# A change to a kernel

A Trainium2 kernel in Tile. Each change is traced through the code before it is run; then its result is given, and at the end why.

## The kernel

This version passes the check below. Parts that the changes do not touch are left out, as marked.

~~~python
from contextlib import ExitStack
import concourse.bass as bass
import concourse.tile as tile
from concourse import mybir
from concourse.bass import ds
from concourse.masks import make_identity
from concourse._compat import with_exitstack
F32 = mybir.dt.float32
BF16 = mybir.dt.bfloat16
I32 = mybir.dt.int32
AF = mybir.ActivationFunctionType
OP = mybir.AluOpType
AX = mybir.AxisListType
DVE = mybir.EngineType.DVE
PSUM = bass.MemoryType.PSUM
DRAM = bass.MemoryType.DRAM
P = 128
# ... lines 18 to 22 left out
CC = P * TC
NL = CC // P
WC = 144
WS = 32
CAP = 32
GS = 5
J = 6
SLACK = 64
NOWHERE = 99.0
@with_exitstack
def gnn_kernel(ctx, tc, x, src, dst, ea, ew, W1, b1, W2, b2, fcw, fcrw, attn, loopw, out):
    nc = tc.nc
    N, D = x.shape
    E = src.shape[0]
    assert D == P
    NB = -(-N // P)
    NP = max(N + WC, NB * P)
# ... lines 40 to 45 left out
    CF, crem = divmod(E, CC)
    assert crem % TC == 0 and 0 < crem
    NC = CF + 1
    assert 9 <= NC <= 64
    batches, c0 = [], 0
# ... lines 51 to 54 left out
    NT = len(batches)
    GP = N // P // 4
    BP = 4 * GP
    HB = BP // 2
    G = GP + GS
    F = 5
    NF = G * F + GS
    firsts = [min(max(c * CC * N // E, 0), N - 1) for c in range(NC)]
    lows = [max(f - SLACK, 0) for f in firsts]
    highs = [min(f + SLACK, N - 1) for f in firsts]
    NK = max(min(h + WC - 1, N - 1) // P - l // P + 1 for l, h in zip(lows, highs))
    NK = min(NK, NB)
    blos = [min(l // P, NB - NK) for l in lows]
    const = ctx.enter_context(tc.tile_pool(name="const", bufs=1))
    dram = ctx.enter_context(tc.tile_pool(name="dram", bufs=1, space=DRAM))
    keep = ctx.enter_context(tc.tile_pool(name="keep", bufs=1))
    g1 = dram.tile([N, D], F32, name="g1")
    g2 = dram.tile([N, D], F32, name="g2")
    x1d = dram.tile([N, D], F32, name="x1d")
    zd = dram.tile([N, D], F32, name="zd")
    asd_d = dram.tile([NB * P, 2], F32, name="asd_d")
    md = dram.tile([NB * P, 1], F32, name="md")
    masks = dram.tile([NC, P, GP * P], BF16, name="masks")
# ... lines 78 to 108 left out
    before = const.tile([P, P], F32, name="before")
    behind = const.tile([P, P], F32, name="behind")
    for to in (before, behind):
# ... lines 112 to 137 left out
    swt = keep.tile([P, NC, G], F32, name="swt")
# ... lines 139 to 150 left out
    same = keep.tile([P, NT, P + 1], BF16, name="same")
    last = keep.tile([P, NT, P], BF16, name="last")
# ... lines 153 to 157 left out
    def load_rows(eng, to, of):
        cut = CF // 16 * 16
        body = of[0 : CF * CC].rearrange("(s c) -> s c", c=CC)
        if cut:
            eng.dma_start(to[0:cut, :], body[0:cut, :])
        if cut < CF:
            eng.dma_start(to[cut:CF, :], body[cut:CF, :])
        eng.dma_start(to[CF:NC, 0:crem], of[None, CF * CC : E])
        eng.dma_start(to[CF:NC, crem:CC, None], of[None, E - 1 : E, None].to_broadcast([1, CC - crem, 1]))
    def store_blocks(eng, table, of, b0, n):
        b1_ = min(b0 + n, NB)
        full = min(b1_, NB - 1)
        if full > b0:
            eng.dma_start(table[b0 * P : full * P, :].rearrange("(b p) f -> p b f", p=P), of[:, : full - b0, :])
        if b1_ == NB:
            eng.dma_start(table[(NB - 1) * P : N, :], of[:tail, NB - 1 - b0, :])
    def load_blocks(to, of):
        full = (NB - 1) * P
        nc.scalar.dma_start(to[:, : NB - 1, :], of[0:full, :].rearrange("(b p) f -> p b f", p=P))
        nc.scalar.dma_start(to[:tail, NB - 1, :], of[full:N, :])
    def by_partition(pool, put, cut):
        for t0 in range(0, TC, 8):
# ... lines 180 to 182 left out
            put(slice(t0, t0 + 8), ps[:, :, :NC].rearrange("p t c -> p c t"))
# ... lines 184 to 189 left out
    def cbase_of(c):
        return nc.values_load(cbase_r[0:1, c : c + 1], engines=[DVE], min_val=lows[c], max_val=highs[c],
                              skip_runtime_bounds_check_because=safe)
    def load_some(eng, to, of, b0, n):
        full = min(b0 + n, NB - 1)
        if full > b0:
            eng.dma_start(to[:, : full - b0, :], of[b0 * P : full * P, :].rearrange("(b p) f -> p b f", p=P))
        if b0 + n >= NB:
            eng.dma_start(to[:tail, NB - 1 - b0, :], of[(NB - 1) * P : N, :])
    def transpose_blocks(pool, to, of, first=0, count=NB):
        for b0 in range(first, min(first + count, NB), 4):
# ... lines 201 to 204 left out
            n = sum(nb for _, nb in some)
            nc.scalar.copy(to[:, b0 * P : b0 * P + n], ps[:, :n])
    def invert(deg, pool, ps_pool):
# ... lines 208 to 210 left out
        nc.vector.tensor_scalar(dinv, pos, -1.0, 1.0, op0=OP.mult, op1=OP.add)
# ... lines 212 to 217 left out
        nc.vector.tensor_scalar(fix, fix, -0.5, 1.5, op0=OP.mult, op1=OP.add)
        nc.vector.tensor_mul(dinv, dinv, fix)
        nc.vector.tensor_mul(dinv, dinv, pos)
        ps = ps_pool.tile([NB, P], F32, name="mm")
# ... lines 222 to 225 left out
    def by_dinv(acc, b0, n, pool):
        w = min(n * P, N - b0 * P)
# ... lines 228 to 232 left out
    def scaled(acc, pool):
        rows = [by_dinv(acc, b0, 4, pool) for b0 in range(0, NB, 4)]
        for r in rows:
            next(r)
            next(r, None)
    def split_parts(to, of, pool, eng=nc.gpsimd):
        left = pool.tile([P, 4, D], F32, name="low", bufs=2)[:, : to.shape[1]]
# ... lines 240 to 243 left out
    def table_of(inT, w, table, hot, acc, pool, wp, beside=None):
        nc.vector.memset(acc[:, N:], 0.0)
        for b0 in range(0, NB, 4):
            some = blocks[b0 : b0 + 4]
            ps = pool.tile([P, 4, D], F32, name="mm")
            st = wp.tile([P, 4, D], F32, name="rows", bufs=2)
# ... lines 250 to 253 left out
            if hot is not None and b0 < BP:
                split_parts(hot[:, b0 : b0 + 4], st, wp)
# ... lines 256 to 258 left out
            n = sum(nb for _, nb in some)
            nc.scalar.copy(acc[:, b0 * P : b0 * P + n], ps[:, :n])
            if beside:
                beside()
# ... lines 263 to 281 left out
    def whole(some, b0):
        n = sum(nb == P for _, nb in some)
        return [(P, slice(0, n))] * (n > 0) + [(some[-1][1], slice(n, n + 1))] * (n < len(some))
    def x1_of(acc, b0, n, xp, pool, to_hot):
        some = blocks[b0 : b0 + n]
        w = sum(nb for _, nb in some)
        at = slice(b0 * P, b0 * P + w)
        xt = xp.tile([P, 4, D], F32, name="xt")
        load_some(nc.sync, xt, x, b0, n)
        scale = by_dinv(acc, b0, n, xp)
        next(scale)
        yield
        next(scale, None)
        nc.scalar.activation(acc[:, at], acc[:, at], AF.Sigmoid, bias=cols[:, 1:2])
        yield
        ps = pool.tile([P, 4, D], F32, name="mm")
# ... lines 298 to 302 left out
        yield from normed(xt, some, b0, xp)
        store_blocks(nc.sync, x1d, xt, b0, n)
        yield
        x1T = xp.tile([P, 512], F32, name="x1T")
        ps = pool.tile([P, 512], F32, name="mm")
# ... lines 308 to 311 left out
        st = xp.tile([P, 4, D], F32, name="zrows")
# ... lines 313 to 322 left out
        store_blocks(nc.sync, zd, st, b0, n)
        yield
        ps = pool.tile([P, 512], F32, name="mm")
        nc.tensor.matmul(ps[:, :w], wfl, x1T[:, :w], start=True, stop=True)
        nc.scalar.copy(acc[:, at], ps[:, :w])
        if to_hot and b0 < BP:
            m = min(n, BP - b0)
            part = xp.tile([P, 4, 3, D], BF16, name="part", bufs=1)
            nc.scalar.copy(part[:, :m, 0, :], st[:, :m])
            yield
            left = xp.tile([P, 4, D], F32, name="low")[:, :m]
            nc.vector.tensor_sub(left, st[:, :m], part[:, :m, 0, :])
            nc.vector.tensor_copy(part[:, :m, 1, :], left)
            nc.vector.tensor_sub(part[:, :m, 2, :], left, part[:, :m, 1, :])
            nc.sync.dma_start(hz[:, b0 : b0 + m], part[:, :m])
    def out_of(sum_x, sum_r, b0, n, xp, pool, tag):
        some = blocks[b0 : b0 + n]
        fin = xp.tile([P, 4, D], F32, name="fin", bufs=1)
        load_some(nc.sync, fin, x1d, b0, n)
        yield
        agg = pool.tile([P, 4, D], F32, name="agg", tag=tag)
        for b, nb in some:
# ... lines 345 to 350 stand in the diff
        yield from normed(fin, some, b0, xp)
        store_blocks(nc.sync, out, fin, b0, n)
    class Pieces:
        def __init__(self, start):
            self.ahead = [(min((b0 + n) * P, N), start(b0, n)) for b0, n in groups]
            self.at = None
            next(self.ahead[0][1])
        def go(self, low, steps):
            while steps > 0:
                if self.at is None:
                    if not self.ahead or self.ahead[0][0] > low:
                        return
                    self.at = self.ahead.pop(0)[1]
                    if self.ahead:
                        next(self.ahead[0][1])
                if next(self.at, self) is self:
                    self.at = None
                steps -= 1
    def node_masks(c, wp):
        wm = wp.tile([P, G, WC], F32, name="wm")
        nc.vector.tensor_tensor(wm, iota[:, None, :WC].to_broadcast([P, G, WC]),
                                sdst[:, c, :, None].to_broadcast([P, G, WC]), op=OP.is_equal)
        return wm
    def pick(c, mask, hot, table, ps_g, wp, gots=4, fars=12, between=None):
        rows = []
        if between:
            wm = node_masks(c, wp)
        for g0 in range(0, GP, 4):
            n = min(4, GP - g0)
            ps = ps_g.tile([P, 4, D], F32, name="g")
            for g in range(n):
                for k in range(3):
                    for q in range(4):
                        nc.tensor.matmul(ps[32 * q : 32 * q + 32, g, :],
                                         mask[:, (g0 + g) * P + 32 * q : (g0 + g) * P + 32 * q + 32],
                                         hot[:, 4 * (g0 + g) + q, k, :], start=k == 0, stop=k == 2)
            got = wp.tile([P, 4, D], F32, name="got", bufs=gots)
            for g in range(n):
                nc.scalar.activation(got[:, g, :], ps[:, g, :], AF.Copy, scale=swt[:, c, g0 + g : g0 + g + 1])
            rows += [got[:, g, :] for g in range(n)]
            if between:
                between(g0 // 4)
        for g in range(GS):
            got = wp.tile([P, D], F32, name="far", bufs=fars)
            nc.gpsimd.indirect_dma_start(
                out=got, out_offset=None, in_=table[:, :],
                in_offset=bass.IndirectOffsetOnAxis(ap=sidx[:, c, g : g + 1], axis=0))
            rows.append(got)
        if not between:
            wm = node_masks(c, wp)
        return c, rows, wm
    def weigh(held):
        c, rows, wm = held
        for g in range(GP, G):
            nc.scalar.activation(wm[:, g, :], wm[:, g, :], AF.Copy, scale=swt[:, c, g : g + 1])
    PARTS = -(-GP // 4)
    def scattering(held, ps_w, count=PARTS):
        c, rows, wm = held
        ps = ps_w.tile([P, WC], F32, name="win")
        for g in range(G):
            nc.tensor.matmul(ps, rows[g], wm[:, g, :], start=g == 0, stop=g == G - 1)
            if (g + 1) * count // G > g * count // G:
                yield ps
    def scatter(held, ps_w):
        return next(scattering(held, ps_w, 1))
    def add_in(acc, c, ps):
        at = cbase_of(c)
        nc.vector.tensor_add(acc[:, ds(at, WC)], acc[:, ds(at, WC)], ps)
    rightA = ctx.enter_context(ExitStack())
    accp1 = rightA.enter_context(tc.tile_pool(name="accp1", bufs=1, side="right"))
    edges = ctx.enter_context(ExitStack())
    ed = edges.enter_context(tc.tile_pool(name="ed", bufs=1, side="right"))
# ... lines 423 to 426 left out
    rec = ed.tile([P, NC, TC, F], BF16, name="rec")
    v3 = ed.tile([P, NC, J, 3], BF16, name="v3")
    bpj = ed.tile([P, NC], F32, name="bpj")
    with tc.tile_pool(name="prep", bufs=1) as prep, tc.tile_pool(name="ps_p", bufs=3, space=PSUM) as ps_mm, \
            tc.tile_pool(name="ps_s", bufs=2, space=PSUM) as ps_sm:
        dst_i = prep.tile([NC, CC], I32, name="dst_i")
        src_i = prep.tile([NC, CC], I32, name="src_i")
        ew_f = prep.tile([NC, CC], F32, name="ew_f")
# ... lines 435 to 440 left out
        for to, of in ((w1, W1), (w2, W2), (wf, fcw), (wfr, fcrw), (wl, loopw)):
# ... lines 442 to 445 left out
        dst_f = prep.tile([NC, CC], F32, name="dst_f")
        nc.vector.tensor_copy(dst_f, dst_i)
        src_f = prep.tile([NC, CC], F32, name="src_f")
        nc.gpsimd.tensor_copy(src_f, src_i)
        nc.vector.tensor_tensor(dst_i[:, : CC - 1], dst_f[:, : CC - 1], dst_f[:, 1:], op=OP.is_gt)
        nc.vector.tensor_reduce(odd[:NC, 0:1], dst_i[:, : CC - 1], AX.X, OP.max)
        ends = prep.tile([NC, 2], F32, name="ends")
        nc.vector.tensor_reduce(ends[:, 0:1], dst_f, AX.X, OP.min)
        nc.vector.tensor_reduce(ends[:, 1:2], dst_f, AX.X, OP.max)
# ... lines 455 to 463 left out
        for c in range(NC):
            nc.gpsimd.memset(lim[:, 0, c : c + 1], float(lows[c]))
# ... lines 466 to 474 left out
        nc.vector.tensor_reduce(odd[0:1, 1:2], bad.rearrange("o k c -> o (k c)"), AX.X, OP.max)
# ... lines 476 to 488 left out
        nc.vector.tensor_scalar(pw, pad, -1.0, 1.0, op0=OP.mult, op1=OP.add)
# ... lines 490 to 494 left out
        nc.vector.tensor_reduce(odd[:, 5:6], dl.rearrange("p c t -> p (c t)"), AX.X, OP.max)
        nc.vector.tensor_scalar(odd[:, 5:6], odd[:, 5:6], float(J), None, op0=OP.is_ge)
        nc.vector.tensor_copy(dlb, dl)
        nc.vector.tensor_scalar_add(bpj, relc[:, :, 0], float(J))
        v = prep.tile([P, NC, J], F32, name="v")
        eq = prep.tile([P, NC, TC], F32, name="eq")
        for j in range(J):
            nc.vector.scalar_tensor_tensor(eq, dl, float(j), wts, op0=OP.is_equal, op1=OP.mult)
            nc.vector.tensor_reduce(v[:, :, j], eq, AX.X, OP.add)
# ... lines 504 to 508 left out
        nc.vector.tensor_copy(rec[:, :, :, 0], k_i)
        nc.gpsimd.tensor_copy(rec[:, :, :, 1], relc)
# ... lines 511 to 517 left out
        for to in (blk, grp):
            nc.vector.tensor_scalar(to[:, NC - 1, :], to[:, NC - 1, :], p99[:, 0:1], None, op0=OP.add)
        parts(lambda k: rec[:, :, :, 2 + k], wts, nc.gpsimd)
        d_i = prep.tile([P, NC], I32, name="d_i")
        d_f = prep.tile([P, NC], F32, name="d_f")
        nc.vector.tensor_tensor(d_i, relc[:, :, 0], bb[:, 0, :], op=OP.add)
        nc.vector.tensor_scalar(d_i, d_i, 7, None, op0=OP.arith_shift_right)
        nc.vector.tensor_tensor(d_f, d_i, bb[:, 1, :], op=OP.subtract)
        nc.vector.tensor_tensor(oh5, iota[:, None, :NK].to_broadcast([P, NC, NK]),
                                d_f[:, :, None].to_broadcast([P, NC, NK]), op=OP.is_equal)
        ps = ps_mm.tile([P, 4, D], F32, name="mm")
# ... lines 529 to 532 left out
        for k, to in enumerate((wfT[:, :D], wfrT, wfl, ar_row)):
# ... lines 534 to 538 left out
    hot = hotp.enter_context(tc.tile_pool(name="hot", bufs=1)).tile([P, BP, 3, D], BF16, name="hot")
# ... lines 540 to 543 left out
    sp = sorting.enter_context(tc.tile_pool(name="sort", bufs=2))
    ps_r = sorting.enter_context(tc.tile_pool(name="ps_r", bufs=1, space=PSUM))
    ps_c = sorting.enter_context(tc.tile_pool(name="ps_c", bufs=1, space=PSUM))
# ... lines 547 to 549 left out
    def sort():
        for c0 in range(0, NC, BATCH):
            cs = range(c0, min(c0 + BATCH, NC))
            n = len(cs)
            some = slice(c0, c0 + n)
            rank = sp.tile([P, BATCH, TC], F32, name="rank")
            for c in cs:
# ... lines 557 to 566 left out
                for h in range(2):
                    ks = slice(h * HB, h * HB + HB)
                    full = ps[:, h, : HB * TC].rearrange("p (k t) -> p k t", t=TC)
# ... lines 570 to 595 left out
            pre = ps_c.tile([P, 2, BATCH], F32, name="rec")
# ... lines 597 to 613 left out
            slots = sp.tile([P, BATCH, NF], F32, name="slots")
            for c in cs:
                ohm = sp.tile([P, P, TC], BF16, name="ohm")
# ... lines 617 to 620 left out
                put = sp.tile([P, TC, NF], BF16, name="put")
# ... lines 622 to 626 left out
                ps = ps_c.tile([P, NF], F32, name="rec")
                for t in range(TC):
                    nc.tensor.matmul(ps, ohm[:, :, t], put[:, t, :], start=t == 0, stop=t == TC - 1)
                nc.scalar.copy(slots[:, c - c0, :], ps)
                yield
            field = slots[:, :n, : G * F].rearrange("p c (g f) -> p c g f", f=F)
            sr = sp.tile([P, BATCH * GP], BF16, name="sr")
            nc.vector.tensor_copy(sr[:, : n * GP].rearrange("p (c g) -> p c g", g=GP), field[:, :, :GP, 0])
            ps = ps_c.tile([BATCH * GP, P], F32, name="rec")
            nc.tensor.matmul(ps[: n * GP, :], sr[:, : n * GP], identb, start=True, stop=True)
            srT = sp.tile([BATCH * GP, P], BF16, name="srT")
            nc.vector.tensor_copy(srT[: n * GP, :], ps[: n * GP, :])
            nc.sync.dma_start(srd[some, :].rearrange("c (g s) -> (c g) s", s=P), srT[: n * GP, :])
            nc.vector.tensor_copy(sdst[:, some, :], field[:, :, :, 1])
            nc.vector.tensor_add(swt[:, some, :], field[:, :, :, 2], field[:, :, :, 3])
            nc.vector.tensor_add(swt[:, some, :], swt[:, some, :], field[:, :, :, 4])
            nc.vector.scalar_tensor_tensor(sidx[:, some, :], slots[:, :n, G * F :], float(P), field[:, :, GP:, 0],
                                           op0=OP.mult, op1=OP.add)
            yield
    done = [0]
    work = sort()
    def sort_to(steps):
        while done[0] < steps:
            done[0] += 1
            next(work)
# ... lines 652 to 654 left out
    with tc.tile_pool(name="xs0", bufs=1) as xp, tc.tile_pool(name="ps_d", bufs=3, space=PSUM) as ps_mm, \
            tc.tile_pool(name="ps_dw", bufs=2, space=PSUM) as ps_w:
        xT = xp.tile([P, NP], F32, name="xT")
        for b0 in range(0, NB, 8):
            xs0 = xp.tile([P, 8, D], F32, name="xs0", bufs=3)
# ... lines 660 to 663 left out
        for c in range(NC):
            m = xp.tile([P, WJ], BF16, name="dm", bufs=3)
            nc.vector.tensor_scalar(m, iotab, bpj[:, c : c + 1], None, op0=OP.is_equal)
            ps = ps_w.tile([3, WC], F32, name="win")
            for j in range(J):
                nc.tensor.matmul(ps, v3[:, c, j, :], m[:, J - j : J - j + WC], start=j == 0, stop=j == J - 1)
            at = cbase_of(c)
            nc.vector.tensor_add(deg3[:, ds(at, WC)], deg3[:, ds(at, WC)], ps)
            sort_to(steps_to(0) * (c + 1) // NC)
        deg = xp.tile([P, NB], F32, name="deg")
        nc.vector.memset(deg, 1.0)
        ps = ps_w.tile([P, NB], F32, name="win")
# ... lines 676 to 679 left out
        invert(deg, xp, ps_mm)
        table_of(xT, w1, g1, hot, acc1, ps_mm, xp, lambda: sort_to(min(done[0] + 1, steps_to(NC - 1))))
    with tc.tile_pool(name="conv", bufs=2) as wp, tc.tile_pool(name="ps_g", bufs=3, space=PSUM) as ps_g, \
            tc.tile_pool(name="ps_w", bufs=2, space=PSUM) as ps_w:
        rows_in = {}
        def slot_rows(c):
            if c < NC:
                rows_in[c] = wp.tile([P, GP * P], BF16, name="mask", bufs=4)
                nc.sync.dma_start(rows_in[c], srd[c : c + 1, :].to_broadcast([P, GP * P]))
        def slot_masks(c):
            mask = rows_in.pop(c)
            nc.vector.tensor_scalar(mask, mask, iotap, None, op0=OP.is_equal)
            nc.sync.dma_start(masks[c], mask)
            return mask
        start, total = done[0], steps_to(NC - 1)
# ... lines 695 to 697 left out
        mask, held, win = slot_masks(0), None, None
        for c in range(NC):
            to = min(total, start + -(-(total - start) * (c + 1) // max(NC - BATCH, 1)))
            to = max(to, steps_to(min(c + 2, NC - 1)))
            sort_to((done[0] + to + 1) // 2)
            if win is not None:
                add_in(acc1, c - 2, win)
            new = pick(c, mask, hot, g1, ps_g, wp, 6, 12)
            sort_to(to)
            slot_rows(c + 2)
            if c + 1 < NC:
                mask = slot_masks(c + 1)
            if held is not None:
                weigh(held)
                win = scatter(held, ps_w)
            held = new
        add_in(acc1, NC - 2, win)
        weigh(held)
        add_in(acc1, NC - 1, scatter(held, ps_w))
    sorting.close()
    edges.close()
    with tc.tile_pool(name="rows1", bufs=4) as xp:
        scaled(acc1, xp)
# ... lines 721 to 723 left out
    acc2 = leftB.enter_context(tc.tile_pool(name="accp2", bufs=1)).tile([P, NP], F32, name="acc2")
    with tc.tile_pool(name="tab2", bufs=2) as wp, tc.tile_pool(name="ps_t", bufs=3, space=PSUM) as ps_mm:
        table_of(acc1, w2, g2, hot, acc2, ps_mm, wp)
    rightA.close()
    with tc.tile_pool(name="conv2", bufs=2) as wp, tc.tile_pool(name="arp", bufs=2) as ap_, \
            tc.tile_pool(name="rows2", bufs=1) as rp, tc.tile_pool(name="x1p", bufs=2) as xp, \
            tc.tile_pool(name="ps_g2", bufs=4, space=PSUM) as ps_g, \
            tc.tile_pool(name="ps_w2", bufs=2, space=PSUM) as ps_w, tc.tile_pool(name="ps_m2", bufs=2, space=PSUM) as ps_mm:
        def row_work():
            h_i = rp.tile([P, NT, P + 2], I32, name="h_i", tag="i")
            nc.gpsimd.memset(h_i, -1)
            for b, (c0, n) in enumerate(batches):
                at = lambda r: (c0 * NL + r - 1) * P - 1
                rows = [r for r in range(n * NL + 2) if at(r) >= 0 and at(r) + P + 2 <= E]
                r0, m = rows[0], len(rows)
                nc.sync.dma_start(h_i[r0 : r0 + m, b, :], bass.AP(tensor=dst.tensor, offset=dst.offset + at(r0), ap=[[P, m], [1, P + 2]]))
                if b == 0:
                    nc.sync.dma_start(h_i[1:2, b, 1:], dst[None, 0 : P + 1])
                if b == NT - 1:
                    for r in range(r0 + m, n * NL + 2):
                        if at(r) < E:
                            nc.sync.dma_start(h_i[r : r + 1, b, : E - at(r)], dst[None, at(r) : E])
            yield
            h_f = rp.tile([P, NT, P + 2], F32, name="h_f", tag="f")
# ... lines 748 to 750 left out
            nc.vector.tensor_scalar(last, same[:, :, 1:], -1.0, 1.0, op0=OP.mult, op1=OP.add)
            filled = rp.tile([P, NT], F32, name="filled")
            nc.vector.tensor_reduce(filled, same[:, :, 1:P], AX.X, OP.min)
            nc.vector.tensor_reduce(odd[:, 3:4], filled, AX.X, OP.max)
            yield
            d_i = rp.tile([NC, CC], I32, name="d_i", tag="i")
            load_rows(nc.sync, d_i, dst)
            yield
            d_f = rp.tile([NC, CC], F32, name="d_f", tag="f")
# ... lines 760 to 776 left out
            nc.vector.tensor_reduce(odd[:NC, 2:3], d_f, AX.X, OP.max)
            nc.vector.tensor_scalar(odd[:NC, 2:3], odd[:NC, 2:3], float(WS), None, op0=OP.is_ge)
# ... lines 779 to 781 left out
            for s in range(NL // 2):
                q = s % 4
                nc.tensor.matmul(ps[WS * q : WS * q + WS, s // 4, :NC], offc[:, s : s + 1].to_broadcast([NC, WS]),
                                 ident[:NC, :NC], start=True, stop=True)
            nc.vector.tensor_scalar(place, ps[:, :, :NC], iotaq, None, op0=OP.add)
            yield
            s_i = rp.tile([NC, CC], I32, name="s_i", tag="i")
# ... lines 789 to 791 left out
            s_b = rp.tile([NC, CC], BF16, name="s_b")
# ... lines 793 to 795 left out
            s_j = rp.tile([NC, CC], I32, name="s_j", tag="i")
# ... lines 797 to 803 left out
        def edge_dots(c, et):
            n = P if c < CF else crem // TC
            nc.vector.tensor_mul(et[:n], et[:n], ar_row[:n, None, :].to_broadcast([n, TC, D]))
            nc.vector.tensor_reduce(dots[:n, c, :], et[:n], AX.X, OP.add)
        nc.gpsimd.memset(asd, 0.0)
        pieces = Pieces(lambda b0, n: x1_of(acc2, b0, n, xp, ps_mm, True))
        held = None
        slots_of, ets = {}, {}
        def load_chunk(c):
            if c < NC:
                slots_of[c] = wp.tile([P, GP * P], BF16, name="mask", bufs=3)
                nc.sync.dma_start(slots_of[c], masks[c])
                n = P if c < CF else crem // TC
                ets[c] = ap_.tile([P, TC, D], F32, name="et")
                nc.sync.dma_start(ets[c][:n], ea[c * CC : c * CC + n * TC, :].rearrange("(p t) f -> p t f", t=TC))
        with tc.manual_schedule():
            load_chunk(0)
            for c in range(NC):
                ready = lows[max(c - 1, 0)]
# ... lines 823 to 841 stand in the diff
            weigh(held)
            add_in(acc2, NC - 1, scatter(held, ps_w))
            pieces.go(N, 999)
        nc.sync.dma_start(asd_d[:, :].rearrange("(b p) k -> p b k", p=P), asd)
        nc.vector.memset(adp, 0.0)
        left = rp.tile([P, 2, NB], F32, name="left")
        nc.vector.tensor_copy(left, asd.rearrange("p b k -> p k b"))
        parts(lambda k: adp[:, :, k, :NB], left, nc.vector)
    right_r = ctx.enter_context(ExitStack())
    sum_r = right_r.enter_context(tc.tile_pool(name="sumr", bufs=1, side="right")).tile([P, NP], F32, name="sum_r")
# ... lines 852 to 860 stand in the diff
        nc.sync.dma_start(adgd[None, 0:P], zero)
        nc.sync.dma_start(adgd[None, (NC * NL + 1) * P :], zero)
        a_d = lp.tile([P, 3, J, NB], BF16, name="a_d", bufs=1)
        for j in range(J):
            ps = ps_c.tile([P, 3, NB], F32, name="rec")
            nc.tensor.matmul(ps, wide[:, P + j : 2 * P + j], adp[:, 1, :, :NB], start=True, stop=j == 0)
            if j:
                nc.tensor.matmul(ps, wide[:, j : P + j], adp[:, 1, :, 1:], start=False, stop=True)
            nc.scalar.copy(a_d[:, :, j, :], ps)
        rks = {}
        HC = CC // 2
        def sources(i):
            if i < 2 * NC:
                rks[i] = lp.tile([P, HC], BF16, name="rk", bufs=3)
                nc.sync.dma_start(rks[i], srow[i // 2, None, i % 2 * HC : (i % 2 + 1) * HC].to_broadcast([P, HC]))
        def ends(c0, n):
            dk = lp.tile([P, 4 * P], BF16, name="dk", bufs=1)
# ... lines 878 to 884 stand in the diff
                    nc.tensor.matmul(ps[:, c], dk[:, c * P : (c + 1) * P], a_d[:, k, :, lo : lo + NK], start=k == 0, stop=k == 2)
            yield
            got = lp.tile([P, 4, J, NK], F32, name="got", bufs=1)
            near = lp.tile([P, 4, J], F32, name="near", bufs=1)
            adg = lp.tile([P, 4, TC], F32, name="adg")
            one = lp.tile([P, 4, TC], F32, name="one", bufs=1)
            nc.vector.tensor_tensor(got[:, :n], ps[:, :n], oh5[:, c0 : c0 + n, None, :].to_broadcast([P, n, J, NK]), op=OP.mult)
            nc.vector.tensor_reduce(near[:, :n, :], got[:, :n], AX.X, OP.add)
            for j in range(J):
                to = one if j else adg
                nc.vector.scalar_tensor_tensor(to[:, :n], dlb[:, c0 : c0 + n, :], float(j),
                                               near[:, :n, j : j + 1].to_broadcast([P, n, TC]), op0=OP.is_equal, op1=OP.mult)
                nc.vector.tensor_add(adg[:, :n], one[:, :n] if j else dots[:, c0 : c0 + n, :], adg[:, :n])
            nc.sync.dma_start(adgd[P + c0 * CC : P + (c0 + n) * CC].rearrange("(c p t) -> p c t", p=P, t=TC), adg[:, :n])
        def starts(c):
            for h in range(2):
                of = slice(h * NL // 2, (h + 1) * NL // 2)
                sources(2 * c + h + 2)
                mk = rks.pop(2 * c + h)
                nc.vector.tensor_scalar(mk, mk, iotap, None, op0=OP.is_equal)
# ... lines 905 to 910 stand in the diff
                        nc.tensor.matmul(ps[:, s, :], mk[:, s * P : (s + 1) * P], adp[:, 0, k, :NB], start=k == 0, stop=k == 2)
                yield
                sel = lp.tile([P, NL // 2, NB], F32, name="sel", bufs=1)
                nc.vector.tensor_mul(sel, ps, ohb.rearrange("p b s -> p s b"))
                nc.vector.tensor_reduce(asr[:, 1 + c * NL + of.start : 1 + c * NL + of.stop], sel, AX.X, OP.add)
        ready = {}
        def softmax(b):
            c0, n = batches[b]
# ... lines 919 to 925 stand in the diff
            part_ = lp.tile([P, P], F32, name="part", bufs=1)
            full_ = lp.tile([P, P], F32, name="full", bufs=1)
            bias_ = lp.tile([P, P], F32, name="bias", bufs=1)
            sm_ = lp.tile([P, 4], F32, name="sm")
            e, part, full, bias, sm = (t[:R] for t in (e_, part_, full_, bias_, sm_))
            first, go, end = same[:R, b, :P], same[:R, b, 1:], last[:R, b, :]
# ... lines 932 to 938 stand in the diff
                nc.vector.tensor_copy(sm[:, k : k + 1], ps[:R])
# ... lines 940 to 951 stand in the diff
            nc.vector.tensor_tensor_scan(part, bias, e, sm[:, 0:1], op0=OP.add, op1=OP.max)
            yield from spread(part, 1)
            nc.vector.tensor_sub(e, e, full)
# ... lines 955 to 960 stand in the diff
            nc.vector.tensor_tensor_scan(part, first, e, sm[:, 2:3], op0=OP.mult, op1=OP.add)
            yield from spread(part, 3)
            nc.vector.tensor_scalar_max(full, full, 1.0)
# ... lines 964 to 970 stand in the diff
            yield
            aw = lp.tile([P, MB * NL], F32, name="aw")
            nc.scalar.copy(aw[:, : n * NL], ps[:, 1 : R - 1])
            al3 = lp.tile([P, MB, TC, 3], BF16, name="al3")
            parts(lambda k: al3[:, :n, :, k], al[:, :n, :], nc.vector)
            ready[b] = al3, aw.rearrange("p (c s) -> p c s", s=NL)
        def scores():
            for b, (c0, n) in enumerate(batches):
                c0, c1 = c0 + (b > 0), min(c0 + n, NC - 1)
                for c in range(c0, c1 + 1, 4):
                    yield from ends(c, min(4, c1 + 1 - c))
                for c in range(c0, c1 + 1):
# ... lines 983 to 998 stand in the diff
            nc.vector.tensor_tensor(ohg, iotab[:, None, :G].to_broadcast([P, TC, G]),
                                    pg[:, c, :, None].to_broadcast([P, TC, G]), op=OP.is_equal)
# ... lines 1001 to 1022 stand in the diff
            nc.vector.tensor_mul(ms, ms, aw[:, i, :, None].to_broadcast([P, NL, WS]))
# ... lines 1024 to 1029 stand in the diff
                    for q in range(4):
# ... lines 1031 to 1037 stand in the diff
            if ng:
# ... lines 1039 to 1084 stand in the diff
    SG = max(k for k in range(1, P + 1) if E % k == 0)
    with tc.tile_pool(name="slow", bufs=1) as sl, tc.tile_pool(name="ps_o", bufs=2, space=PSUM) as ps_mm, \
            tc.tile_pool(name="ps_y2", bufs=1, space=PSUM) as ps_m2:
        nc.vector.tensor_reduce(odd[:, 6:7], spilled, AX.X, OP.max)
        nc.vector.tensor_scalar(odd[:, 6:7], odd[:, 6:7], float(GS * P), None, op0=OP.is_gt)
        nc.vector.tensor_reduce(odd[:, 7:8], odd[:, 0:7], AX.X, OP.max)
        ps = ps_mm.tile([1, P], F32, name="mm")
        nc.tensor.transpose(ps, odd[:, 7:8], ident)
        any_ = sl.tile([1, 1], F32, name="any_")
        nc.vector.tensor_reduce(any_, ps, AX.X, OP.max)
# ... lines 1095 to 1100 left out
        def over_edges(table, acc):
            with tc.For_i(0, E, SG) as e:
                d_i = column(dst, e, I32, "d_i")
                w_e = column(ew, e, F32, "w_e")
                if table is None:
# ... lines 1106 to 1113 left out
                with tc.For_i(0, NB * P, P) as at:
# ... lines 1115 to 1118 left out
                    nc.vector.tensor_add(acc[:, ds(at, P)], acc[:, ds(at, P)], ps)
                    nc.vector.tensor_scalar_sub(d_f, d_f, float(P))
        def scores(e, with_max):
# ... lines 1122 to 1126 left out
            for k, i in enumerate((s_i, d_i)):
# ... lines 1128 to 1134 left out
            nc.vector.tensor_reduce(sc, pr, AX.X, OP.add)
# ... lines 1136 to 1148 left out
            nc.gpsimd.indirect_dma_start(out=zr, out_offset=None, in_=zd[:, :],
                                         in_offset=bass.IndirectOffsetOnAxis(ap=s_i, axis=0))
            return d_f, zr, er, sc
        with tc.If(slow > 0):
            own = sl.tile([P, NP], F32, name="own_s")
            sum_x = sl.tile([P, NP], F32, name="sum_x")
            sum_r = sl.tile([P, NP], F32, name="sum_rs")
# ... lines 1156 to 1175 left out
            table_of(sum_x, w2, g2, None, own, ps_mm, sl)
            over_edges(g2, own)
            for b0 in range(0, NB, 4):
                for _ in x1_of(own, b0, 4, sl, ps_mm, False):
# ... lines 1180 to 1183 left out
            with tc.For_i(0, E, SG) as e:
                d_f, _, _, sc = scores(e, False)
                with tc.For_i(0, NB, 1) as b:
# ... lines 1187 to 1193 left out
                    nc.vector.tensor_reduce(top1, ps, AX.X, OP.max)
# ... lines 1195 to 1198 left out
            nc.vector.memset(sum_r, 0.0)
            nc.vector.memset(den, 0.0)
            with tc.For_i(0, E, SG) as e:
                d_f, zr, er, sc = scores(e, True)
                with tc.For_i(0, NB * P, P) as at:
                    m = sl.tile([SG, P], F32, name="m")
                    nc.vector.tensor_scalar(m, iota[:SG, :P], d_f[:, 0:1], sc[:, 0:1], op0=OP.is_equal, op1=OP.mult)
                    for to, of in ((sum_x, zr), (sum_r, er), (den, ones)):
                        ps = ps_m2.tile([P, P], F32, name="mm2")
                        nc.tensor.matmul(ps, of[:SG, :], m, start=True, stop=True)
                        nc.vector.tensor_add(to[:, ds(at, P)], to[:, ds(at, P)], ps)
# ... lines 1210 to 1212 left out
            for to in (sum_x, sum_r):
                nc.vector.tensor_mul(to, to, den)
            nc.vector.tensor_add(sum_x, sum_x, own)
            for b0 in range(0, NB, 4):
                for _ in out_of(sum_x, sum_r, b0, 4, sl, ps_m2, "mm2"):
# ... lines 1218 to 1220 left out
def kernel(**inputs):
# ... lines 1222 to 1226 left out
    for name in _INS:
        a = _np.ascontiguousarray(inputs[name])
        arrays[f"in_{name}_dram"] = a
        args.append(nc.dram_tensor(f"in_{name}_dram", a.shape, mybir.dt.from_np(a.dtype), kind="ExternalInput").ap())
# ... lines 1231 to 1235 left out
~~~

## The check

Each version is built for the chip and then run in the instruction-level simulator with its race detector on. The run must end, and the outputs must be finite and agree with the reference within bounds. A version can fail by a data race, a semaphore race, a deadlock, NaN or inf, wrong values, a read of memory that it has not written, or a refusal by the build. The simulator fills memory that was never written with NaN and refuses most reads of bytes that still belong to an earlier tile. Tile gives a tile its slot at its first write; tiles of one tag take their slots in the order in which the code first writes them, while other ready work may be reordered; a deadlock over slots is found when the kernel is built.

## Change 1, to the kernel above

~~~diff
--- before.py
+++ after.py
@@ -345,6 +345,7 @@
             of = slice(b * P, b * P + nb)
             nc.tensor.matmul(agg[:nb, b - b0, :], sum_r[:, of], wfrT, start=True, stop=False)
             nc.tensor.matmul(agg[:nb, b - b0, :], sum_x[:, of], ident, start=False, stop=True)
+        yield
         for p, k in whole(some, b0):
             nc.vector.scalar_tensor_tensor(fin[:p, k, :], agg[:p, k, :], 0.0, fin[:p, k, :], op0=OP.max, op1=OP.add)
         yield
@@ -823,19 +824,15 @@
                 load_chunk(c + 1)
                 if held is not None:
                     weigh(held)
-                    adding = scattering(held, ps_w)
-                wins = []
-                def between(i):
-                    if held is not None:
-                        wins.append(next(adding))
-                    if i == PARTS // 2:
-                        pieces.go(ready, 1)
-                new = pick(c, slots_of.pop(c), hot, g2, ps_g, wp, 6, between=between)
+                new = pick(c, slots_of.pop(c), hot, g2, ps_g, wp, 6)
+                pieces.go(ready, 1)
+                if held is not None:
+                    win = scatter(held, ps_w)
                 edge_dots(c, ets.pop(c))
                 next(rows_of, None)
                 pieces.go(ready, 1)
                 if held is not None:
-                    add_in(acc2, c - 1, wins[-1])
+                    add_in(acc2, c - 1, win)
                 held = new
             for _ in rows_of:
                 pass
@@ -852,9 +849,9 @@
     nc.gpsimd.memset(sum_r, 0.0)
     with tc.tile_pool(name="look", bufs=2) as lp, tc.tile_pool(name="conv3", bufs=2) as wp, \
             tc.tile_pool(name="mov", bufs=2) as mp, tc.tile_pool(name="outp", bufs=2) as xp, \
-            tc.tile_pool(name="ps_g3", bufs=3, space=PSUM) as ps_g, tc.tile_pool(name="ps_w3", bufs=1, space=PSUM) as ps_w, \
+            tc.tile_pool(name="ps_g3", bufs=2, space=PSUM) as ps_g, tc.tile_pool(name="ps_w3", bufs=1, space=PSUM) as ps_w, \
             tc.tile_pool(name="ps_r3", bufs=1, space=PSUM) as ps_r, tc.tile_pool(name="ps_k3", bufs=1, space=PSUM) as ps_k, \
-            tc.tile_pool(name="ps_c3", bufs=2, space=PSUM) as ps_c:
+            tc.tile_pool(name="ps_s3", bufs=1, space=PSUM) as ps_s, tc.tile_pool(name="ps_c3", bufs=2, space=PSUM) as ps_c:
         MB = max(n for _, n in batches)
         zero = lp.tile([1, P], F32, name="zero", bufs=1)
         nc.vector.memset(zero, 0.0)
@@ -878,7 +875,8 @@
             nc.sync.dma_start(dk[:, : n * P], drow[c0 : c0 + n, :].rearrange("(o c) p -> o (c p)", o=1).to_broadcast([P, n * P]))
             yield
             nc.vector.tensor_scalar(dk[:, : n * P], dk[:, : n * P], iotap, None, op0=OP.is_equal)
-            ps = ps_c.tile([P, 4, J, NK], F32, name="rec")
+            yield
+            ps = ps_s.tile([P, 4, J, NK], F32, name="rec")
             for c in range(n):
                 lo = blos[c0 + c]
                 for k in range(3):
@@ -905,6 +903,7 @@
                 ohb = lp.tile([P, NB, NL // 2], BF16, name="ohb")
                 nc.vector.tensor_tensor(ohb, iota_t[:, :NB, : NL // 2], blks[:, c, None, of].to_broadcast([P, NB, NL // 2]),
                                         op=OP.is_equal)
+                yield
                 ps = ps_k.tile([P, NL // 2, NB], F32, name="k")
                 for s in range(NL // 2):
                     for k in range(3):
@@ -919,7 +918,8 @@
             R = n * NL + 2
             ad = lp.tile([P, P], F32, name="ad", bufs=1)
             nc.sync.dma_start(ad[:R, :], adgd[c0 * CC : c0 * CC + R * P].rearrange("(r j) -> r j", j=P))
-            ps = ps_c.tile([P, P], F32, name="rec")
+            yield
+            ps = ps_s.tile([P, P], F32, name="rec")
             nc.tensor.transpose(ps[:R, :], asr[:, c0 * NL : c0 * NL + R], ident)
             yield
             e_ = lp.tile([P, P], F32, name="e", bufs=1)
@@ -932,7 +932,7 @@
             nc.vector.tensor_add(e, ps[:R, :], ad[:R, :])
             nc.vector.scalar_tensor_tensor(e, e, SLOPE, e, op0=OP.mult, op1=OP.max)
             def moved(k, of, way):
-                ps = ps_c.tile([P, 1], F32, name="rec")
+                ps = ps_s.tile([P, 1], F32, name="rec")
                 nc.tensor.matmul(ps[:R], way[:R, :R], of, start=True, stop=True)
                 return ps
             def took(k, ps):
@@ -940,12 +940,14 @@
             def spread(of, k):
                 nc.vector.tensor_tensor(of, of, end, op=OP.mult)
                 nc.vector.tensor_tensor_scan(full[:, ::-1], go[:, ::-1], of[:, ::-1], 0.0, op0=OP.mult, op1=OP.add)
+                yield
                 ps = moved(k, full[:, 0:1], behind)
                 yield
                 took(k, ps)
                 nc.vector.tensor_tensor_scan(full[:, ::-1], go[:, ::-1], of[:, ::-1], sm[:, k : k + 1], op0=OP.mult, op1=OP.add)
             nc.vector.tensor_scalar(bias, first, 1.0, BIG, op0=OP.subtract, op1=OP.mult)
             nc.vector.tensor_tensor_scan(part, bias, e, -BIG, op0=OP.add, op1=OP.max)
+            yield
             ps = moved(0, part[:, P - 1 :], before)
             yield
             took(0, ps)
@@ -955,6 +957,7 @@
             nc.scalar.activation(e, e, AF.Exp)
             yield
             nc.vector.tensor_tensor_scan(part, first, e, 0.0, op0=OP.mult, op1=OP.add)
+            yield
             ps = moved(2, part[:, P - 1 :], before)
             yield
             took(2, ps)
@@ -964,7 +967,8 @@
             nc.vector.reciprocal(full, full)
             nc.vector.tensor_mul(e, e, full)
             nc.sync.dma_start(shd[c0 * CC : (c0 + n) * CC].rearrange("(r j) -> r j", j=P), e_[1 : R - 1, :])
-            ps = ps_c.tile([P, P], F32, name="rec")
+            yield
+            ps = ps_s.tile([P, P], F32, name="rec")
             nc.tensor.transpose(ps[:, :R], e, ident[:R, :R])
             al = lp.tile([P, MB, TC], F32, name="al", bufs=1)
             nc.sync.dma_start(al[:, :n, :], shd[c0 * CC : (c0 + n) * CC].rearrange("(c p t) -> p c t", p=P, t=TC))
@@ -983,16 +987,16 @@
                     yield from starts(c)
                 yield from softmax(b)
                 yield
+        def steps_of(b):
+            n = min(batches[b][0] + batches[b][1], NC - 1) - batches[b][0] + (b == 0)
+            return 3 * -(-n // 4) + 4 * n + 16
         for i in range(2):
             sources(i)
         steps = scores()
         next(steps)
         for b0 in range(0, BP, GP):
             nc.scalar.dma_start(hot[:, b0 : b0 + GP], hz[:, b0 : b0 + GP])
-        def deal(count):
-            for _ in range(count):
-                next(steps, None)
-        def shares(c, al3, i):
+        def share_masks(c, al3, i):
             ohm = mp.tile([P, P, TC], BF16, name="ohm", bufs=1)
             nc.vector.tensor_tensor(ohm, iota_t, pm[:, c, None, :].to_broadcast([P, P, TC]), op=OP.is_equal)
             ohg = mp.tile([P, TC, G], BF16, name="ohg", bufs=1)
@@ -1001,22 +1005,25 @@
             put = mp.tile([P, TC, G, 3], BF16, name="put", bufs=1)
             nc.vector.tensor_tensor(put, ohg[:, :, :, None].to_broadcast([P, TC, G, 3]),
                                     al3[:, i, :, None, :].to_broadcast([P, TC, G, 3]), op=OP.mult)
+            return ohm, put
+        def shares(ohm, put):
             ps = ps_c.tile([P, G, 3], F32, name="rec")
             for t in range(TC):
                 nc.tensor.matmul(ps, ohm[:, :, t], put[:, t], start=t == 0, stop=t == TC - 1)
-            nc.vector.tensor_reduce(swt[:, c, :], ps, AX.X, OP.add)
-        def edge_part(c, aw, i):
-            k = min(NL, -(-(E - c * CC) // P))
-            full = k if c < CF else crem // P
-            ets = []
-            for s0 in range(0, k, NL // 2):
-                et = mp.tile([P, NL // 2, D], F32, name="et", bufs=3)
+            return ps
+        edges_in = {}
+        def load_edges(i):
+            c, s0 = i // 2, i % 2 * (NL // 2)
+            k = -(-(E - c * CC) // P)
+            if c < NC and s0 < k:
+                full = NL if c < CF else crem // P
+                edges_in[i] = et = mp.tile([P, NL // 2, D], F32, name="et", bufs=3)
                 e0, m = c * CC + s0 * P, min(max(full - s0, 0), NL // 2)
                 if m:
                     nc.sync.dma_start(et[:, :m, :], ea[e0 : e0 + m * P, :].rearrange("(s p) f -> p s f", p=P))
                 if s0 <= full < min(k, s0 + NL // 2):
                     nc.sync.dma_start(et[: crem % P, m, :], ea[e0 + m * P : E, :])
-                ets.append(et)
+        def edge_masks(c, aw, i):
             ms = mp.tile([P, NL, WS], F32, name="ms", bufs=1)
             nc.vector.tensor_tensor(ms, iota[:, None, :WS].to_broadcast([P, NL, WS]),
                                     rels[:, c, :, None].to_broadcast([P, NL, WS]), op=OP.is_equal)
@@ -1024,6 +1031,10 @@
             pl = mp.tile([P, NL // 8, WC], F32, name="pl", bufs=1)
             nc.vector.tensor_tensor(pl, iota[:, None, :WC].to_broadcast([P, NL // 8, WC]),
                                     place[:, :, c : c + 1].to_broadcast([P, NL // 8, WC]), op=OP.is_equal)
+            return ms, pl
+        def edge_sums(c, ms):
+            k = min(NL, -(-(E - c * CC) // P))
+            full = k if c < CF else crem // P
             ps = ps_r.tile([P, NL // 8, D], F32, name="r")
             for g in range(NL // 8):
                 for half in range(2):
@@ -1031,7 +1042,8 @@
                         s = 8 * g + 2 * q + half
                         if s < k:
                             p = P if s < full else crem % P
-                            nc.tensor.matmul(ps[WS * q : WS * q + WS, g, :], ms[:p, s, :], ets[g][:p, s % 8, :], start=half == 0,
+                            nc.tensor.matmul(ps[WS * q : WS * q + WS, g, :], ms[:p, s, :],
+                                             edges_in[2 * c + g][:p, s % 8, :], start=half == 0,
                                              stop=half == 1 or s + 1 == k)
             sw = mp.tile([P, NL // 8, D], F32, name="sw")
             ng, rest = divmod((k + 1) // 2, 4)
@@ -1039,46 +1051,84 @@
                 nc.scalar.copy(sw[:, :ng, :], ps[:, :ng, :])
             if rest:
                 nc.scalar.copy(sw[: WS * rest, ng, :], ps[: WS * rest, ng, :])
+            return sw, [P] * ng + ([WS * rest] if rest else [])
+        def edge_places(sw, sizes, pl):
             ps = ps_c.tile([P, WC], F32, name="rec")
-            sizes = [P] * ng + ([WS * rest] if rest else [])
             for g, p in enumerate(sizes):
                 nc.tensor.matmul(ps, sw[:p, g, :], pl[:p, g, :], start=g == 0, stop=g == len(sizes) - 1)
             return ps
+        POINTS = 2 * PARTS + 2
+        spots = []
+        for b, (c0, n) in enumerate(batches):
+            more = steps_of(b + 1) if b + 1 < NT else 0
+            last_ = POINTS * max(n - 1, 1)
+            spots += [min(more, -(-more * (k + 1) // last_)) - min(more, -(-more * k // last_)) for k in range(POINTS * n)]
+        spots = iter(spots)
+        def deal():
+            for _ in range(next(spots)):
+                next(steps, None)
+        def batch_of(c):
+            b = next(b for b, (c0, n) in enumerate(batches) if c0 <= c < c0 + n)
+            while b not in ready:
+                next(steps)
+            return *ready[b], c - batches[b][0]
+        masks_in = {}
+        def load_masks(c):
+            if c < NC:
+                masks_in[c] = wp.tile([P, GP * P], BF16, name="mask", bufs=2)
+                nc.sync.dma_start(masks_in[c], masks[c])
         pieces = Pieces(lambda b0, n: out_of(acc2, sum_r, b0, n, xp, ps_c, "rec"))
-        held = None
-        for b, (c0, n) in enumerate(batches):
-            while b not in ready:
-                deal(1)
-            al3, aw = ready[b]
-            more = 2 * (batches[b + 1][1] + 1) + 14 if b + 1 < NT else 0
-            done, points = 0, 0
-            for c in range(c0, c0 + n):
-                def beside():
-                    nonlocal done, points
-                    points += 1
-                    to = min(more, -(-more * points // (4 * max(n - 1, 1))))
-                    deal(to - done)
-                    done = to
-                mask = wp.tile([P, GP * P], BF16, name="mask", bufs=2)
-                nc.sync.dma_start(mask, masks[c])
-                shares(c, al3, c - c0)
-                beside()
-                new = pick(c, mask, hot, zd, ps_g, wp, fars=11)
-                beside()
+        while 0 not in ready:
+            next(steps)
+        with tc.manual_schedule():
+            load_masks(0)
+            load_edges(0)
+            al3, aw, i = batch_of(0)
+            nc.vector.tensor_reduce(swt[:, 0, :], shares(*share_masks(0, al3, i)), AX.X, OP.add)
+            held = edge = None
+            for c in range(NC):
+                load_masks(c + 1)
+                load_edges(2 * c + 1)
+                load_edges(2 * c + 2)
+                aw, i = batch_of(c)[1:]
+                low = lows[max(c - 1, 0)]
+                wins, now, adding = [], {}, None
                 if held is not None:
                     weigh(held)
-                    win = scatter(held, ps_w)
-                ps = edge_part(c, aw, c - c0)
-                beside()
+                    adding = scattering(held, ps_w)
+                def between(part):
+                    deal()
+                    if adding is not None:
+                        wins.append(next(adding))
+                    if part == 0:
+                        if edge is not None:
+                            now["sum"] = edge_places(*edge)
+                        now["edge"] = edge_masks(c, aw, i)
+                    elif part == 1:
+                        if edge is not None:
+                            add_in(sum_r, c - 1, now["sum"])
+                        pieces.go(low, 1)
+                        if c + 1 < NC:
+                            al3, _, k = batch_of(c + 1)
+                            now["share"] = share_masks(c + 1, al3, k)
+                    deal()
+                new = pick(c, masks_in.pop(c), hot, zd, ps_g, wp, 4, 11, between)
+                if c + 1 < NC:
+                    shared = shares(*now["share"])
+                deal()
+                ms, pl = now["edge"]
+                edge = *edge_sums(c, ms), pl
+                if c + 1 < NC:
+                    nc.vector.tensor_reduce(swt[:, c + 1, :], shared, AX.X, OP.add)
                 if held is not None:
-                    add_in(acc2, c - 1, win)
+                    add_in(acc2, c - 1, wins[-1])
                 held = new
-                add_in(sum_r, c, ps)
-                pieces.go(lows[c], 1)
-                beside()
-        weigh(held)
-        add_in(acc2, NC - 1, scatter(held, ps_w))
-        pieces.go(N, 999)
+                deal()
+                pieces.go(low, 1)
+            add_in(sum_r, NC - 1, edge_places(*edge))
+            weigh(held)
+            add_in(acc2, NC - 1, scatter(held, ps_w))
+            pieces.go(N, 999)
     right_r.close()
     leftB.close()
     hotp.close()
~~~

### Trace

Step 1. The hunks in order.
- `out_of`: a new `yield` between the `agg` matmuls and the `scalar_tensor_tensor` that reads `agg`. It touches PSUM tag "rec" and the generator's step count.
- conv2: `pick` loses `between`; `scatter(held, ps_w)` comes after it. Touches tags "got", "far", "wm", "win".
- Pools: `ps_g3` 3 to 2 bufs, new `ps_s3` with 1.
- `ends`, `softmax`, `moved`, `spread`: PSUM tiles move to `ps_s`, with new yields. `starts` gains a yield.
- `steps_of` is new; `deal(count)` goes.
- `shares` is split into `share_masks` and `shares`; `edge_part` into `load_edges`, `edge_masks`, `edge_sums`, `edge_places`.
- The conv3 loop is rewritten inside `tc.manual_schedule()`, with `spots`, `batch_of`, `load_masks`, and `pieces.go` at two places in each trip.

Step 2. PSUM total. Before: 3+1+1+1+2 = 8 banks. After: ps_g3 2, ps_w3 1, ps_r3 1, ps_k3 1, ps_s3 1, ps_c3 2 = 8. The PSUM page gives 8 banks of 2 KiB per partition. The `ps_s` tile `[P, 4, J, NK]` stood before in a one-bank tag of `ps_c`, so the sum holds.

Step 3. Is one `ps_s` slot enough? In `ends`, `ps` is written, then yielded, then read by the multiply into `got`. In `softmax` the transpose is read by `tensor_add(e, ps[:R, :], ad[:R, :])` before `moved(0, ...)` writes the next tile, each `took` precedes the next `moved`, and the last `ps` is copied to `aw`. One generator runs all of these in sequence, so only one is live at a time.

Step 4. Does `steps_of` count the yields? `ends` has 3 per group of four and `starts` 2 per half, 4 per chunk. `softmax` has 2 + 2 + 2 + 1 + 2 + 2 + 1 + 1 = 13, plus one after it, 14 against the constant 16. The surplus of two only starts the next batch's steps early. `batch_of` has `while b not in ready: next(steps)`, so a shortage is covered too. `deal` is called 2*PARTS + 2 = POINTS times a trip and `spots` holds POINTS entries per chunk, so `next(spots)` never runs out.

Step 5. conv2 without `between`. `got` has 6 slots; chunks c-1 and c together need 2*PARTS. That fits for PARTS up to 3; N is not printed, so PARTS stays unknown here. `far` needs 10 of 12. `wm` has 2 slots and `node_masks(c)` now comes at the end of `pick`, while c-1 is live and c-2 was consumed by the previous trip's `scatter`. `weigh(held)` still precedes the scatter. Nothing certain fails.

Step 6. conv3 `got` with 4 slots. At PARTS 3 and, as an example, G 14, chunk c-1 holds three tiles and part 0 of chunk c takes the fourth. `between(0)` then issues rows 0 to 4 of the old scatter, which finishes old tile 0; part 1 can take its slot. `scattering` yields exactly PARTS times, the last at g = G-1, so `wins[-1]` is complete. This also works up to PARTS 3.

Step 7. The edge buffers. `et` has 3 slots: before trip c tile 2c is loaded; the trip loads 2c+1 and 2c+2. Their slots come from 2c-2 and 2c-1, both read by `edge_sums(c-1)` in the previous trip. For the last chunk `s0 < k` skips an absent half and `if s < k` never indexes it. `pl` has one slot, and `edge_places(*edge)` of c-1 stands before `edge_masks(c)`. `ms` was read in the previous `edge_sums`. In order throughout.

Step 8. The "rec" tag of `ps_c`, 2 slots, with `agg` now held over a yield. If `agg` is written at the end of trip c, `now["sum"]` is the second tile; `add_in(sum_r, ...)` and then `pieces.go` free both before `shares`. If `agg` is written in part 1, `shared` is second, freed by the `tensor_reduce` before the final `pieces.go`. Two suffice.

Step 9. Are the columns that `out_of` reads final? At trip c, `low = lows[max(c - 1, 0)]`. Outstanding adds to `acc2` are c-1 and later, each with `at` at least `lows[c-1]`; `sum_r` is complete through c-1 at part 1. Groups end at or below `low`, so they are final.

Step 10. The SBUF tile of `out_of` under the new schedule. `fin = xp.tile([P, 4, D], F32, name="fin", bufs=1)` followed by `load_some(nc.sync, fin, x1d, b0, n)` and a yield. One slot. `Pieces.__init__` runs `next(self.ahead[0][1])`, so group 0 has written `fin` before the loop. At the first admitted group, `go` does `self.at = self.ahead.pop(0)[1]` and then `if self.ahead: next(self.ahead[0][1])`: the load of group 1 into `fin` is issued before group 0 has taken its second step.
Question: what frees the slot? Group 0's last accesses are `scalar_tensor_tensor(fin...)`, `normed(fin, ...)` and `store_blocks(nc.sync, out, fin, b0, n)`, all in later calls of `next(self.at, self)`.
Before, this ran with reordering allowed, so group 0's work could go ahead of the waiting load. Now `with tc.manual_schedule():` encloses every `go`, and, read by its name, keeps the written order. The load of group 1 on `nc.sync` waits for a release that includes a store later on the same `nc.sync` queue. That is a cycle: the store sits behind the load that waits for it.

Step 11. Could another line close it? The diff does not touch the `fin` line, and the pool's `bufs=2` is overridden by `bufs=1`. In conv2 the same prefetch uses `xt = xp.tile([P, 4, D], F32, name="xt")` with the pool's two buffers, so that manual block has a second slot for the early load; `fin` has none. If no group were admitted in the loop, `pieces.go(N, 999)` inside the same block would do the same pop and early load. Only a single group would avoid it; the line that forms `groups` is left out, but `out_of` and the other row passes work in groups of four blocks, and PARTS of at least 2 (needed by `part == 1`) means more than one such group.

Step 12. The rest of the loop. The closures read `edge`, `aw`, `i`, `low` set in the same trip; `mask` has 2 slots and `load_masks(c + 1)` takes the one that `pick(c-1)` finished. Nothing else is met earlier.

Step 13. Forecast: the certain fault on the printed order is the single `fin` slot, asked for by the next group before the current group is done, inside a fixed order. The build should report a deadlock over slots. The remaining doubt is how strictly `manual_schedule` holds the order, and that PARTS above 3 would also end in a slot deadlock.

Verdict before the run: it deadlocks (chance of passing: 8 in 100).

### Result

The version deadlocked.

~~~text
DeadlockException: Deadlock detected!
Tile fin_30047 (needed by I-30048, InstDMACopy from kernel.py::196) is waiting for a slot of tag 'fin' (without tag= or offset=, a tile's tag is its name) of pool 'outp' (bufs=1); all of that tag's slots are held by fin_26930.
Tile far_31331 (needed by I-31334, InstDMACopy from kernel.py::396) is waiting for a slot of tag 'far' (without tag= or offset=, a tile's tag is its name) of pool 'conv3' (bufs=11); all of that tag's slots are held by far_30512, far_30516, far_30520, far_30524, far_30528, far_30923, far_30927, far_30931, far_30935, far_30939, far_31327.
If the tiles on a line above must be live at the same time, raise bufs= for their tag or give some of them another tag.
  line 1282, in kernel: with tile.TileContext(nc) as tc:
~~~

## Trying a fix

Step 10 found this fault: `fin_30047` is the next group's early load, `fin_26930` the current group's tile in the only slot of 'outp'. The 'far' line is likely the consequence: 11 held slots behind stalled work. A repair must issue that load after the current group's store; moving it inside `go` needs no further SBUF.

~~~diff
--- before.py
+++ after.py
@@ -363,8 +363,8 @@
                         return
                     self.at = self.ahead.pop(0)[1]
+                if next(self.at, self) is self:
+                    self.at = None
                     if self.ahead:
                         next(self.ahead[0][1])
-                if next(self.at, self) is self:
-                    self.at = None
                 steps -= 1
     def node_masks(c, wp):
~~~

Each group's first step now follows the previous group's `store_blocks` in the written order, so the load of `fin` waits only for earlier work, and one slot suffices. No tile is added. Conv2 shares `Pieces`: its load of `xt` comes later, which needs fewer live tiles. The step counts stay as they were. The remaining risk is a second fault in the rewritten conv3 loop, such as slots of `got` or `rec`, that this one hid. Chance of passing: 77 in 100.

The patched version passed the check.

The run confirms that the moved load clears the deadlock and that the build and check pass; the patched version was not run on a chip. The patch cures the fault. "Each group's first step now follows" fails for group 0, whose first step stays in `__init__`. "A repair must issue that load after the current group's store" is too strict as a general rule: a second slot for `fin`, for which the message allows by "raise bufs=", is another way if SBUF has room for it; it was not run. The patch gives up conv2's early load beside the current group, which two `xt` slots allowed; no run tested conv2 with the move alone.

## Why change 1 failed

The rule, from the message and the code: in a fixed order, a tile that needs the only slot of its tag may not be asked for before its holder's last access is written, if that access then sits behind the request on the same engine's queue, as the store does here on `nc.sync`. The passing kernel has the same early start and the same `bufs=1`, but its conv3 loop stood outside `tc.manual_schedule()`, so the current group's work could be ordered ahead of the waiting load.

On a chip. The build stops while the instructions are being ordered, so no program exists and nothing reaches a chip.

The trace in hindsight. Step 10 decided it. One detail of step 12 is wrong: `edge` is not set in the same trip but at the end of the previous one, which is what `edge_places(*edge)` for chunk c-1 needs, so its conclusion stands. Step 11 rests on the left-out `groups`, and step 10 reads `manual_schedule` "by its name"; the result supports both. Step 5 leaves PARTS unknown, and step 13 fears that "PARTS above 3 would also end in a slot deadlock"; the patched version keeps the same `got` counts and builds, so that fault does not arise at this input. The trace did not foresee the `far` wait; it is gone with the patch, which left the `far` slots as they were, so it was a consequence of the `fin` wait.

To carry over. When a loop with an early start of the next item is moved into a fixed order such as `tc.manual_schedule()`, count the slots of every tile written before the item's first `yield`: here a `bufs=1` tile cannot be loaded for the next group while the current group's last access is still to be written.
